# A change to a kernel

A Trainium2 kernel in raw Bass. Each change is traced through the code before it is run; then its result is given, and at the end why.

## The inputs

From the reference program:

~~~python
kernel_name = 'mk_metaformer_d1_conv_nchw128_348d61'
_drawn_inputs = setup_inputs
def setup_inputs(seed: int = 0):
    np.random.seed(seed)
    _w = jnp.asarray
    def _rec_inputs():
        import jax
        import jax.numpy as jnp
        _gk = jax.random.key(seed)
        x = -0.000125 + 0.9999 * jax.random.normal(jax.random.fold_in(_gk, 1), (16, 128, 128, 128), jnp.float32)
        return x
    x = _rec_inputs()
    def _L0_conv_setup():
        import jax, jax.numpy as jnp
        import numpy as np
        HEADS = 4
        DIM_HEAD = 32
        DIM = 128
        HIDDEN = HEADS * DIM_HEAD
        key = jax.random.key(seed)
        k1, k2, k3, k4 = jax.random.split(key, 4)
        b, c, h, w = (16, DIM, 128, 128)
        x = jax.random.normal(k1, (b, c, h, w), dtype=jnp.float32)
        w_qkv = jax.random.normal(k2, (HIDDEN * 3, DIM), dtype=jnp.float32) * (1.0 / np.sqrt(DIM))
        w_out = jax.random.normal(k3, (DIM, HIDDEN), dtype=jnp.float32) * (1.0 / np.sqrt(HIDDEN))
        b_out = jax.random.normal(k4, (DIM,), dtype=jnp.float32) * 0.01
        g = jnp.ones((DIM,), dtype=jnp.float32)
        return {'x': x, 'w_qkv': w_qkv, 'w_out': w_out, 'b_out': b_out, 'g': g}
    _L0_conv_all = _L0_conv_setup()
    _L0_conv_in = {k: v for k, v in _L0_conv_all.items() if k in ('w_qkv', 'w_out', 'b_out', 'g', )}
    del _L0_conv_all
    def _L0_ffn_setup():
        import jax, jax.numpy as jnp
        import numpy as np
        BN_EPS = 1e-05
        key = jax.random.key(seed)
        k1, k2, k3 = jax.random.split(key, 3)
        B, T, I, H = (64, 2048, 128, 128)
        x = jax.random.normal(k1, (B, T, I), dtype=jnp.float32)
        W = jax.random.normal(k2, (H, I), dtype=jnp.float32) * (1.0 / np.sqrt(I))
        V = jnp.linalg.qr(jax.random.normal(k3, (H, H), dtype=jnp.float32))[0]
        gamma = jnp.ones((H,), dtype=jnp.float32)
        beta = jnp.zeros((H,), dtype=jnp.float32)
        return {'x': x, 'W': W, 'V': V, 'gamma': gamma, 'beta': beta}
    _L0_ffn_all = _L0_ffn_setup()
    _L0_ffn_in = {k: v for k, v in _L0_ffn_all.items() if k in ('W', 'V', 'gamma', 'beta', )}
    del _L0_ffn_all
    return {
        "x": x,
        "L0_conv_w_qkv": _L0_conv_in["w_qkv"],
        "L0_conv_w_out": _L0_conv_in["w_out"],
        "L0_conv_b_out": _L0_conv_in["b_out"],
        "L0_conv_g": _L0_conv_in["g"],
        "L0_ffn_W": _L0_ffn_in["W"],
        "L0_ffn_V": _L0_ffn_in["V"],
        "L0_ffn_gamma": _L0_ffn_in["gamma"],
        "L0_ffn_beta": _L0_ffn_in["beta"],
    }
def setup_inputs(seed=0):
    import zlib
    import numpy as np
    out = dict(_drawn_inputs(seed))
    spreads = {'L0_conv_g': (1.0, 0.2), 'L0_ffn_gamma': (1.0, 0.6), 'L0_ffn_beta': (0.0, 0.556)}
    factors = {'L0_conv_w_qkv': 8.0, 'L0_conv_w_out': 8.0}
    for name, (base, spread) in spreads.items():
        noise = np.random.default_rng([zlib.crc32(name.encode()), seed]).standard_normal(out[name].shape)
        drawn = base * np.exp(spread * noise) if base else spread * noise
        out[name] = jnp.asarray(drawn.astype(out[name].dtype))
    for name, factor in factors.items():
        out[name] = (out[name] * factor).astype(out[name].dtype)
    return out
~~~

## The kernel

This version passes the check below. Parts that the changes do not touch are left out, as marked.

~~~python
import numpy as np
import concourse.bass as bass
from concourse import mybir
from contextlib import ExitStack
F32 = mybir.dt.float32
BF16 = mybir.dt.bfloat16
I32 = mybir.dt.int32
ALU = mybir.AluOpType
ACT = mybir.ActivationFunctionType
AX = mybir.AxisListType.X
C = 128
HEADS = 4
DH = C // HEADS
CH = 512
TL = CH // 128
SEG = 1024
SG = 4
ST = CH // SG
T = 64
GS = 4
NG = T // GS
WARM = NG // 2
RING = 2
CONTRACT = 1.01
HEAD = 8
FIRST = 16
D = 7
def build(nc, x, w_qkv, w_out, b_out, g, W, V, gamma, beta, out):
    B, _, N = x.shape
    NC = N // CH
    J = N // SEG
    NB = SEG // T
    COLS = B * J
    CC = COLS // 2
    XP = 1
    IPM = SEG // ST
    TOK = B * N
    assert J % SG == 0 and IPM % 4 == 0 and ST % T == 0 and SG % XP == 0 and NB % 2 == 0 and CC * GS <= 512
    assert 3 * NG <= C and WARM % 2 == 0
    assert NC > FIRST + 8 and NC % 8 == 0 and B >= 4 and B % 2 == 0
    x1_s = nc.dram_tensor("x1_scratch", (NB, C, COLS, T), F32).ap()
    r_s = nc.dram_tensor("r_scratch", (3, NB, XP, T, COLS // XP), BF16).ap()
    x_v = x.rearrange("b c (m s n) -> b c m s n", s=SG, n=SEG)
    with ExitStack() as ctx:
        def sem(name):
            return ctx.enter_context(nc.semaphore(name))
        def sb(name, shape, dt=F32, stack=ctx):
            return stack.enter_context(nc.sbuf_tensor(name, shape, dt))
        bank = [ctx.enter_context(nc.psum_tensor(f"bank{i}", [C, 512], F32)) for i in range(8)]
        ident = sb("ident", [C, C])
        VT = sb("VT", [C, C])
        WzT = sb("WzT", [C, C])
        zbias = sb("zbias", [C, 1])
        r_all = sb("r_all", [C, TOK // C])
        pick = sb("pick", [C, NG, C], BF16)
        r_t = [sb(f"r_t{p}", [C, XP, GS, COLS // XP], BF16) for p in range(2)]
        y = [sb(f"y{c}", [C, RING, GS, CC]) for c in range(2)]
        y_start = [sb(f"y_start{c}", [C, CC]) for c in range(2)]
        n_sweeps = sb("n_sweeps", [1, 1], I32)
        w_in, ident_ok = sem("w_in"), sem("ident_ok")
        wT_ps, cert = sem("wT_ps"), sem("cert")
        wT_sb, setup, setup_pool, dve_chain = (sem(s) for s in ("wT_sb", "setup", "setup_pool", "dve_chain"))
# ... lines 63 to 72 left out
        q_in = [sem(f"q_in{i}") for i in range(4)]
        o_ps, o_sq, o_sum, o_var, o_rstd, o_nrm, on_ps, x1_sb, x1T_ps, s_bn, s_mv, s_var, s_rstd, gram_ps, s_kept, thT_sb = (
            sem(s) for s in ("o_ps", "o_sq", "o_sum", "o_var", "o_rstd", "o_nrm", "on_ps", "x1_sb", "x1T_ps", "s_bn", "s_mv", "s_var",
                             "s_rstd", "gram_ps", "s_kept", "thT_sb"))
        W_mid, qkv_mid = sem("W_mid"), sem("qkv_mid")
        x1_st = [sem(f"x1_st{i}") for i in range(4)]
        r_perm, r_split, r_st, r_zero, pick_ok = (sem(s) for s in ("r_perm", "r_split", "r_st", "r_zero", "pick_ok"))
        bn_c, bn_ps, bn_var, bn_veps, bn_rstd, bn_w, bn_wps, bn_done = (
            sem(s) for s in ("bn_c", "bn_ps", "bn_var", "bn_veps", "bn_rstd", "bn_w", "bn_wps", "bn_done"))
        settled = {e.engine: sem(f"settled_{n}") for n, e in (("sp", nc.sync), ("pool", nc.gpsimd), ("dve", nc.vector))}
        r_in = [sem(f"r_in{p}") for p in range(2)]
        x1_in = [sem(f"x1_in{p}") for p in range(2)]
        out_st = [sem(f"out_st{p}") for p in range(2)]
        start_ok = [sem(f"start_ok{c}") for c in range(2)]
        r_ps = [sem(f"r_ps{c}") for c in range(2)]
        th_ok = [sem(f"th_ok{c}") for c in range(2)]
        z_done = [sem(f"z_done{c}") for c in range(2)]
        pre_ps = [sem(f"pre_ps{c}") for c in range(2)]
        y_sb = [sem(f"y_sb{c}") for c in range(2)]
        slot_free = [sem(f"slot_free{c}") for c in range(2)]
        a = ExitStack()
        def sa(name, shape, dt=F32):
            return sb(name, shape, dt, a)
        wqkv_in = sa("wqkv_in", [C, 3, C])
# ... lines 97 to 104 left out
        WT = sa("WT", [C, C])
        head_mask = sa("head_mask", [C, C])
        tmp = sa("tmp", [C, C])
        small = sa("small", [C, 16])
        cert_row = sa("cert_row", [1, 4])
        minus_half = sa("minus_half", [C, TL])
        veps = sa("veps", [C, 3, TL])
        zeros = sa("zeros", [C, 2 * (C + 1)])
        rP = sa("rP", [C, IPM, COLS])
        rS = sa("rS", [C, 3, IPM, COLS], BF16)
        cov = sa("cov", [C, C + 1])
        Wz = sa("Wz", [C, C])
        xin = sa("xin", [C, 4, CH])
        bn6 = sa("bn6", [C, TL, 6])
        mv = sa("mv", [C, 2, TL, 2])
        rstd = sa("rstd", [C, 2, TL])
# ... lines 121 to 128 left out
        GT = sa("GT", [C, C])
        ctxT = sa("ctxT", [C, C])
        MT = sa("MT", [C, C])
# ... lines 132 to 154 left out
        def settle(eng):
            eng.sem_inc(settled[eng.engine], 1)
        class Step:
            def __init__(self, b, s, k=None, last=B):
                self.b, self.s, self.k, self.last = b, s, k, last
            def has(self, lag):
                if not isinstance(self.b, int):
                    assert 2 * NC + self.s >= lag
                    return True
                n, end = self.b * NC + self.s - lag, (B if lag < NC else self.last) * NC
                if self.k is not None:
                    assert (0 <= n) == (0 <= n + NC - 1 - self.s) and (n < end) == (n + NC - 1 - self.s < end)
                return 0 <= n < end
            def upto(self, lag):
                return self.b * NC + (0 if self.k is None else self.k * 4) + self.s - lag + 1
            def slot(self, lag, ring):
                return (self.s - lag) % ring
            def in_slot(self, lag, ring):
                return self.b * (NC // ring) + (0 if self.k is None else self.k * (4 // ring)) + (self.s - lag) // ring + 1
            def in_image(self, lag):
                return (self.s - lag) % NC if self.k is None else self.k * 4 + (self.s - lag)
            def at(self, s):
                return self.k is None and self.s == s and (not isinstance(self.b, int) or 1 <= self.b <= B)
        A2 = NC + D
        TAIL = D + 5
        class Tail(Step):
            def __init__(self, s, k=None):
                super().__init__(B - 1, s, k)
            def has(self, lag):
                if self.k is not None:
                    assert lag <= self.s < self.s + NC - HEAD
                return 0 <= self.s - lag < NC
        def images(eng, step, tail):
            def image(b, first):
                for s in range(first):
                    step(Step(b, s, None, B - 1))
                with eng.Fori(0, (NC - first) // 4) as k:
                    for s in range(first, first + 4):
                        step(Step(b, s, k, B - 1))
            image(0, FIRST)
            image(1, FIRST)
            with eng.Fori(2, B - 1) as b:
                image(b, HEAD)
            image(B - 1, FIRST)
            for s in range(D):
                step(Step(B, s, None, B - 1))
            for s in range(HEAD):
                if s < 5:
                    step(Step(B, D + s, None, B - 1))
                tail(Tail(s))
            with eng.Fori(0, (NC - HEAD) // 4) as k:
                for s in range(HEAD, HEAD + 4):
                    tail(Tail(s, k))
            for s in range(NC, NC + 6):
                tail(Tail(s))
        def store_r(eng, half):
            dst = r_s.rearrange("e (i k) x t q -> e k t i (x q)", k=ST // T)
            for e in range(3):
                eng.wait_ge(r_split, e + 1)
                for k in range(half, ST // T, 2):
                    eng.dma_start(dst[e, k], rS[k * T:(k + 1) * T, e]).then_inc(r_st, 16)
        a.close()
        x1_t = [sb("x1_t0", [C, COLS, T])]
        if COLS * T < 10240:
            sb("gap", [C, 10240 - COLS * T])
        x1_t.append(sb("x1_t1", [C, COLS, T]))
        th_t = [sb(f"th_t{c}", [C, 2, GS, CC]) for c in range(2)]
        z_b = [[bank[1], bank[2]], [bank[3], bank[4]]]
        r_b = [bank[5], bank[6]]
        out_v = out.rearrange("b c (j k t) -> k c b j t", k=NB, t=T)
        SWEEP = NB * NG
        y0 = [yb[:].rearrange("p (x b j) -> p x b j", x=XP, j=J // XP) for yb in y_start]
        def load_x1(sp, blk, p):
            sp.dma_start(x1_t[p][:], x1_s[bass.ds(blk, 1)].rearrange("o c s t -> (o c) s t")).then_inc(x1_in[p], 16)
        def scan_dma(sp):
            def load_r(blk, p):
                src = r_s[:, bass.ds(blk, 1)].rearrange("e o x (g u) q -> e g (o x) (u q)", u=GS)
                for e in range(3):
                    sp.dma_start(r_t[p][e * NG:(e + 1) * NG].rearrange("g x u q -> g x (u q)"), src[e]).then_inc(r_in[p], 16)
            sp.wait_ge(bn_done, 1)
            sp.wait_ge(r_zero, 2)
            load_r(NB - 1, 1)
            sweeps = sp.value_load(n_sweeps[0:1, 0:1], min_val=1, max_val=J)
            with sp.Fori(0, sweeps) as w:
                def loads(blk, p, used, stored):
                    if used is not None:
                        for c in range(2):
                            sp.wait_ge(th_ok[c], used)
                            settle(sp)
                    load_r(blk, p)
                    if stored is not None:
                        sp.wait_ge(out_st[p], stored)
                        settle(sp)
                    load_x1(sp, blk, p)
                def store(blk, p):
                    for c in range(2):
                        sp.wait_ge(slot_free[c], w * SWEEP + blk * NG + NG + RING)
                        settle(sp)
                    src = x1_t[p][:].rearrange("c (b j) t -> c b j t", j=J)
                    for b in range(B):
                        sp.dma_start(out_v[bass.ds(blk, 1), :, b].rearrange("o c j t -> (o c) j t"), src[:, b]).then_inc(out_st[p], 16)
                stores = w * (NB // 2)
                loads(0, 0, None, None)
                loads(1, 1, w * SWEEP + WARM, None)
                with sp.Fori(0, (NB - 2) // 2) as k:
                    for p in range(2):
                        store(2 * k + p, p)
                        loads(2 * k + 2 + p, p, w * SWEEP + WARM + (2 * k + p + 1) * NG, (stores + k + 1) * 16 * B)
                for p in range(2):
                    store(NB - 2 + p, p)
                for p in range(2):
                    sp.wait_ge(out_st[p], (stores + NB // 2) * 16 * B)
                    settle(sp)
        def scan_tensor(pe):
            def block_steps(group, p, loaded, start, ahead, skip=0):
                n = NG - skip
                def r_piece(g, c):
                    q, h = (p, g + skip) if g < n else (1 - p, g - n)
                    if g in (0, n) and c == 0:
                        pe.wait_ge(r_in[q], 48 * (loaded if q == p else loaded + 1 - p))
                    if not isinstance(group, int) or group + g > 0:
                        pe.wait_ge(th_ok[c], group + g)
                    pe.matmul(r_b[c][:, 0:GS * CC], pick[:, h], r_t[q][:, :, :, c * (CC // XP):(c + 1) * (CC // XP)]
                              .rearrange("e x u q -> e u x q"), start=True, stop=True).then_inc(r_ps[c], 1)
                def z_piece(g, u, c):
                    if u == 0:
                        pe.wait_ge(th_ok[c], group + g + 1)
                    i = pe.matmul(z_b[c][g % 2][:, u * CC:(u + 1) * CC], WzT[:], th_t[c][:, g % 2, u, :],
                                  start=(u == 0), stop=False, skip_group_check=True)
                    if u == GS - 1:
                        i.then_inc(z_done[c], 1)
                if start is not None:
                    for g in range(2):
                        for c in range(2):
                            r_piece(g, c)
                        if g == 0:
                            for u in range(GS):
                                for c in range(2):
                                    z_piece(0, u, c)
                for g in range(n):
                    for u in range(GS):
                        for c in range(2):
                            if g == 0 and u == 0 and start is not None:
                                pe.wait_ge(start_ok[c], start)
                                last = y_start[c][:]
                            else:
                                pe.wait_ge(y_sb[c], (group + g) * GS + u)
                                last = y[c][:, (g if u else g - 1) % RING, (u - 1) % GS, :]
                            pe.matmul(z_b[c][g % 2][:, u * CC:(u + 1) * CC], VT[:], last, start=False, stop=(u == GS - 1),
                                      skip_group_check=True).then_inc(pre_ps[c], 1)
                            if g + 1 < n:
                                z_piece(g + 1, u, c)
                            if u == 1 and (g + 2 < n or ahead and g + 2 == n):
                                r_piece(g + 2, c)
                if ahead:
                    for u in range(GS):
                        for c in range(2):
                            z_piece(n, u, c)
                    for c in range(2):
                        r_piece(n + 1, c)
            block_steps(0, 1, 1, 1, False, NG - WARM)
            sweeps = pe.value_load(n_sweeps[0:1, 0:1], min_val=1, max_val=J)
            with pe.Fori(0, sweeps) as w:
                half = w * (NB // 2)
                first = w * SWEEP + WARM
                block_steps(first, 0, half + 1, w + 2, True)
                with pe.Fori(0, NB // 2 - 1) as k:
                    for i in range(2):
                        block_steps(first + (2 * k + 1 + i) * NG, 1 - i, half + k + 2, None, True)
                block_steps(first + (NB - 1) * NG, 1, half + NB // 2 + 1, None, False)
        def scan_scalar(act):
            def block_steps(group, used, n=NG):
                for g in range(n):
                    for u in range(GS):
                        for c in range(2):
                            act.wait_ge(pre_ps[c], (group + g) * GS + u + 1)
                            if u == 0 and used is not None:
                                act.wait_ge(slot_free[c], used + g + 1)
                            act.activation(y[c][:, g % RING, u, :], z_b[c][g % 2][:, u * CC:(u + 1) * CC], ACT.Sigmoid,
                                           bias=zbias[:]).then_inc(y_sb[c], 1)
            act.wait_ge(bn_done, 1)
            block_steps(0, None, WARM)
            sweeps = act.value_load(n_sweeps[0:1, 0:1], min_val=1, max_val=J)
            with act.Fori(0, sweeps) as w:
                with act.Fori(0, NB) as k:
                    block_steps(w * SWEEP + k * NG + WARM, w * SWEEP + k * NG)
        def scan_vector(dve):
            def block_steps(group, p, loaded, first, ahead, skip=0):
                n = NG - skip
                def scale(g, c):
                    q, h = (p, g + skip) if g < n else (1 - p, g - n)
                    if g in (0, n) and c == 0:
                        dve.wait_ge(x1_in[q], 16 * (loaded if q == p else loaded + 1 - p))
                    dve.wait_ge(r_ps[c], group + g + 1)
                    if not isinstance(group, int) or group + g > 1:
                        dve.wait_ge(z_done[c], group + g - 1)
                    dve.tensor_tensor(th_t[c][:, g % 2].rearrange("p u (x q) -> p u x q", x=XP),
                                      x1_t[q][:, c * CC:(c + 1) * CC, h * GS:(h + 1) * GS].rearrange("p (q x) u -> p u x q", x=XP),
                                      r_b[c][:, 0:GS * CC].rearrange("p (u x q) -> p u x q", u=GS, x=XP),
                                      ALU.mult).then_inc(th_ok[c], 1)
                if first:
                    for g in range(2):
                        for c in range(2):
                            scale(g, c)
                for g in range(n):
                    if g + 2 < n or ahead and g == n - 1:
                        for c in range(2):
                            scale(min(g + 2, n), c)
                if ahead:
                    for c in range(2):
                        scale(n + 1, c)
            for c in range(2):
                dve.memset(y_start[c][:], 0.0).then_inc(start_ok[c], 1)
                dve.sem_inc(slot_free[c], RING)
            block_steps(0, 1, 1, True, False, NG - WARM)
            sweeps = dve.value_load(n_sweeps[0:1, 0:1], min_val=1, max_val=J)
            with dve.Fori(0, sweeps) as w:
                half = w * (NB // 2)
                start = w * SWEEP + WARM
                for c in range(2):
                    dve.wait_ge(y_sb[c], start * GS)
                    ends = y[c][:, RING - 1, GS - 1, :].rearrange("p (x b j) -> p x b j", x=XP, j=J // XP)
                    for x in range(1, XP):
                        dve.tensor_copy(y0[c][:, x], ends[:, x - 1])
                    dve.tensor_copy(y0[c][:, 0, :, 1:J // XP], ends[:, XP - 1, :, 0:J // XP - 1]).then_inc(start_ok[c], 1)
                block_steps(start, 0, half + 1, True, True)
                with dve.Fori(0, NB // 2 - 1) as k:
                    for i in range(2):
                        block_steps(start + (2 * k + 1 + i) * NG, 1 - i, half + k + 2, False, True)
                block_steps(start + (NB - 1) * NG, 1, half + NB // 2 + 1, False, False)
        def scan_pool(pool):
            def block_adds(group, p):
                for g in range(NG):
                    for c in range(2):
                        pool.wait_ge(y_sb[c], (group + g + 1) * GS)
                        dst = x1_t[p][:, c * CC:(c + 1) * CC, g * GS:(g + 1) * GS].rearrange("p (q x) u -> p q x u", x=XP)
                        pool.tensor_tensor(dst, dst, y[c][:, g % RING, :, :].rearrange("p u (x q) -> p q x u", x=XP),
# ... lines 392 to 400 left out
        def _(sp):
# ... lines 402 to 412 left out
            def load_a1(b, c):
                sp.dma_start(xin[:, c % 4, :].rearrange("c (s n) -> c s n", n=ST), chunk(b, c)).then_inc(x_in[c % 4], 16)
# ... lines 415 to 423 left out
            def of(b, s):
                return (b + s // NC, s % NC)
            def image(b, steps):
                for s in range(steps):
                    S = Step(b, s)
# ... lines 429 to 450 left out
            image(B, NC)
            image(B + 1, TAIL)
            for u in range(4):
                sp.wait_ge(x1_st[u], B * (NC // 4) * 16 * (ST // T))
            sp.wait_ge(gram_ps, B * NC)
            load_x1(sp, NB - 1, 1)
            store_r(sp, 0)
            sp.wait_ge(r_st, 3 * (ST // T) * 16)
            scan_dma(sp)
        @block.tensor
        def _(pe):
            pe.wait_ge(w_in, 8 * 16)
            pe.wait_ge(ident_ok, 1)
            pe.wait_ge(qkv_mid, 1)
            srcs = [wqkv_in[:, 0, :], wqkv_in[:, 1, :], wqkv_in[:, 2, :], wout_in[:]]
            for i, s in enumerate(srcs):
                pe.transpose(bank[1][:, i * C:(i + 1) * C], s, ident[:]).then_inc(wT_ps, 1)
            pe.wait_ge(W_mid, 1)
            for i, s in enumerate([W_in[:], V_in[:]]):
                pe.transpose(bank[2][:, i * C:(i + 1) * C], s, ident[:]).then_inc(wT_ps, 1)
            pe.wait_ge(wT_sb, 6)
            pe.matmul(bank[3][:, 0:C], VT[:], VT[:], start=True, stop=True).then_inc(wT_ps, 1)
            pe.wait_ge(cert, 1)
            pe.transpose(bank[3][0:1, C:2 * C], small[:, 0:1], ident[:]).then_inc(wT_ps, 1)
            pe.matmul(bank[0][:, 0:2 * (C + 1)], zeros[:, 0:C], zeros[:], start=True, stop=False, skip_group_check=True)
            pe.wait_ge(setup, 1)
# ... lines 477 to 575 left out
            def tail(S):
                if S.has(0):
                    pe.wait_ge(q_in[S.slot(0, 4)], 16 * S.in_slot(0, 4))
                    if S.k is None and S.s < 2:
                        pe.wait_ge(m_sb, B)
                        pe.wait_ge(o_nrm, (B - 1) * NC)
                        pe.wait_ge(ek_sb, B * NC)
                    else:
                        pe.wait_ge(o_nrm, S.upto(2))
                    for t in range(TL):
                        i = pe.matmul(o_t[S.slot(0, 2)][:, tile(t)], qin[:, S.slot(0, 4), tile(t)], MT[:], start=True, stop=True)
                    i.then_inc(o_ps, 1)
                if S.has(2):
                    pe.wait_ge(o_nrm, S.upto(2))
                    pe.wait_ge(x1_sb, S.upto(3))
                    if S.k is None and S.s == 2:
                        pe.wait_ge(qh_sb, B * NC)
                    for t in range(TL):
                        i = pe.transpose(oq_b[:, tile(t)], onT[:, S.slot(2, 2), tile(t)], ident[:])
                    i.then_inc(on_ps, 1)
                if S.has(3):
                    pe.wait_ge(x1_sb, S.upto(3))
                    if S.k is None and S.s < 5:
                        pe.wait_ge(thT_sb, (B - 1) * NC)
                    else:
                        pe.wait_ge(thT_sb, S.upto(5))
                    for t in range(TL):
                        i = pe.transpose(x1T_t[S.slot(3, 2)][:, tile(t)], x1o[:, S.slot(3, 4), tile(t)], ident[:])
                    i.then_inc(x1T_ps, 1)
                if S.has(5):
                    pe.wait_ge(thT_sb, S.upto(5))
                    for t in range(TL):
                        i = pe.matmul(gram, thT[:, S.slot(5, 2), t, 0:C], thT[:, S.slot(5, 2), t, :], start=False, stop=False,
                                      skip_group_check=True)
                    i.then_inc(gram_ps, 1)
            images(pe, step, tail)
            pe.wait_ge(bn_c, 1)
            pe.matmul(bank[1][:, 0:C + 1], WT[:], cov[:], start=True, stop=True).then_inc(bn_ps, 1)
            pe.wait_ge(bn_w, 1)
            pe.transpose(bank[2][:, 0:C], Wz[:], ident[:]).then_inc(bn_wps, 1)
            pe.wait_ge(bn_done, 1)
            pe.wait_ge(pick_ok, 4)
            scan_tensor(pe)
        @block.scalar
        def _(act):
            act.wait_ge(wT_ps, 6)
            for i, d in enumerate([WqT[:], WkT[:], WvT[:], WoT[:]]):
                act.copy(d, bank[1][:, i * C:(i + 1) * C]).then_inc(wT_sb, 1)
            for i, d in enumerate([WT[:], VT[:]]):
                act.copy(d, bank[2][:, i * C:(i + 1) * C]).then_inc(wT_sb, 1)
            def step(S):
                if S.has(2):
                    act.wait_ge(xh_ps, S.upto(2))
                    if S.has(4):
                        act.wait_ge(q_ps, S.upto(4))
                    act.copy(xh[:, S.slot(2, 2), :], kx_b[:]).then_inc(xh_sb, 1)
                if S.at(4):
                    act.wait_ge(gT_ps, S.b)
                    act.copy(GT[:], q_b[:, 0:C]).then_inc(gT_sb, 1)
                if S.has(A2):
                    act.wait_ge(o_ps, S.upto(A2))
# ... lines 637 to 680 left out
                if S.has(2):
                    if S.has(6):
                        act.wait_ge(g_res, S.upto(6))
                    a4, p = S.slot(2, 4), S.slot(2, 2)
                    act.activation(alpha[:, a4:a4 + 1], nmax[:, 1 - p:2 - p], ACT.Exp, bias=nmax[:, p:p + 1], scale=-1.0).then_inc(al_sb, 1)
            def tail(S):
                if S.has(5):
                    p = S.slot(5, 2)
                    act.wait_ge(s_rstd, S.upto(5))
                    act.wait_ge(gram_ps, S.upto(7))
                    for t in range(TL):
                        i = act.activation(thT[:, p, t, 0:C], x1T_t[p][:, t * C:(t + 1) * C], ACT.Copy, scale=srstd[:, p, t:t + 1])
                    i.then_inc(thT_sb, 1)
                if S.has(0):
                    p = S.slot(0, 2)
                    act.wait_ge(o_ps, S.upto(0))
                    act.wait_ge(o_sum, S.upto(2))
                    act.activation(sq[:, p, :], o_t[p][:], ACT.Square).then_inc(o_sq, 1)
                if S.has(1):
                    p = S.slot(1, 2)
                    act.wait_ge(o_rstd, S.upto(1))
                    act.wait_ge(on_ps, S.upto(3))
                    for t in range(TL):
                        i = act.activation(onT[:, p, t * C:(t + 1) * C], o_t[p][:, t * C:(t + 1) * C], ACT.Copy,
                                           scale=orstd[:, p, t:t + 1])
                    i.then_inc(o_nrm, 1)
            images(act, step, tail)
            store_r(act, 1)
            scan_scalar(act)
        @block.gpsimd
        def _(pool):
            pool.memset(minus_half[:], -0.5)
            pool.memset(ident[:], 0.0).then_inc(setup_pool, 1)
            pool.wait_ge(setup_pool, 1)
            pool.affine_select(out=ident[:], in_=ident[:], compare_op=ALU.not_equal, fill=1.0, base=0,
                               pattern=[[-1, C]], channel_multiplier=1).then_inc(ident_ok, 1)
            pool.memset(pick[:], 0.0).then_inc(pick_ok, 1)
            for e in range(3):
                pool.wait_ge(pick_ok, e + 1)
                pool.affine_select(out=pick[:], in_=pick[:], compare_op=ALU.not_equal, fill=1.0, base=-NG * e,
                                   pattern=[[-1, NG], [0, C]], channel_multiplier=1).then_inc(pick_ok, 1)
            def step(S):
                if S.has(A2 + 3):
                    p = S.slot(A2 + 3, 2)
                    pool.wait_ge(s_mv, S.upto(A2 + 3))
                    if S.has(A2 + 4):
                        pool.wait_ge(s_rstd, S.upto(A2 + 4))
# ... lines 728 to 734 left out
                if S.has(4):
# ... lines 736 to 738 left out
                    pool.tensor_tensor(qhT[:, S.slot(4, 2), :].rearrange("q (h d) -> q h d", d=DH),
                                       qs[:, S.slot(4, 4), :].rearrange("q (h d) -> q h d", d=DH),
                                       q_inv[:, S.slot(4, 2), :].unsqueeze(2).to_broadcast([C, TL * HEADS, DH]),
                                       ALU.mult).then_inc(q_nrm, 1)
                if S.has(A2):
                    p = S.slot(A2, 2)
# ... lines 745 to 775 left out
            def tail(S):
                if S.has(4):
                    p = S.slot(4, 2)
                    pool.wait_ge(s_mv, S.upto(4))
                    pool.wait_ge(s_rstd, S.upto(5))
                    settle(pool)
                    pool.tensor_scalar(veps[:, 2, :], smv[:, p, :, 1], 1e-5, None, ALU.add).then_inc(s_var, 1)
                    pool.wait_ge(thT_sb, S.upto(6))
                    pool.wait_ge(s_kept, S.upto(6))
                    pool.wait_ge(s_var, S.upto(4))
                    pool.tensor_tensor(srstd[:, p, :], veps[:, 2, :], minus_half[:], ALU.pow).then_inc(s_rstd, 1)
                if S.has(0):
                    p = S.slot(0, 2)
                    pool.wait_ge(o_sum, S.upto(0))
                    pool.wait_ge(o_rstd, S.upto(1))
                    settle(pool)
                    pool.tensor_scalar(veps[:, 1, :], ssq[:, p, :], 1.0 / C, 1e-5, ALU.mult, ALU.add).then_inc(o_var, 1)
                    pool.wait_ge(o_nrm, S.upto(2))
                    pool.wait_ge(o_var, S.upto(0))
                    pool.tensor_tensor(orstd[:, p, :], veps[:, 1, :], minus_half[:], ALU.pow).then_inc(o_rstd, 1)
                if S.has(4):
                    pool.wait_ge(s_rstd, S.upto(4))
                    pool.tensor_copy(r_all[:, bass.ds((S.upto(4) - 1) * TL, TL)], srstd[:, S.slot(4, 2), :]).then_inc(s_kept, 1)
            images(pool, step, tail)
            pool.wait_ge(bn_var, 1)
# ... lines 801 to 806 left out
        def _(dve):
            step_n = [0]
            def chain(ins):
                step_n[0] += 1
                ins.then_inc(dve_chain, 1)
                dve.wait_ge(dve_chain, step_n[0])
            chain(dve.memset(head_mask[:], 0.0))
            for h in range(HEADS):
                dve.memset(head_mask[h * DH:(h + 1) * DH, h * DH:(h + 1) * DH], 1.0)
            dve.memset(zeros[:], 0.0)
            for p in range(2):
                dve.memset(r_t[p][:], 0.0).then_inc(r_zero, 1)
            chain(dve.memset(thT[:, :, :, C:C + 1], 1.0))
            for i in range(4):
                chain(dve.memset(xhT[:, i, :, C:C + 1], 1.0))
            dve.wait_ge(w_in, 8 * 16)
            chain(dve.tensor_reduce(w_mean[:], wqkv_in[:], AX, ALU.add))
            chain(dve.tensor_scalar(w_mean[:], w_mean[:], 1.0 / C, None, ALU.mult))
            dve.tensor_tensor(wqkv_in[:], wqkv_in[:], w_mean[:].unsqueeze(2).to_broadcast([C, 3, C]), ALU.subtract).then_inc(qkv_mid, 1)
            chain(dve.tensor_reduce(small[:, 3:4], b_rows[:], AX, ALU.add))
            chain(dve.tensor_scalar(small[:, 4:5], small[:, 3:4], 1.0 / C, None, ALU.mult))
            chain(dve.tensor_scalar(bias_rows[:], b_rows[:], small[:, 4:5], 1.0 / HEADS, ALU.subtract, ALU.mult))
            chain(dve.tensor_reduce(small[:, 14:15], W_in[:], AX, ALU.add))
            chain(dve.tensor_scalar(small[:, 15:16], small[:, 14:15], 1.0 / C, None, ALU.mult))
            dve.tensor_scalar(W_in[:], W_in[:], small[:, 15:16], None, ALU.subtract).then_inc(W_mid, 1)
            dve.wait_ge(W_mid, 1)
            dve.wait_ge(wT_sb, 6)
# ... lines 834 to 836 left out
            dve.wait_ge(wT_ps, 7)
            dve.tensor_reduce(small[:, 0:1], bank[3][:, 0:C], AX, ALU.add, apply_absolute_value=True).then_inc(cert, 1)
            dve.wait_ge(wT_ps, 8)
            chain(dve.tensor_reduce(cert_row[:, 0:1], bank[3][0:1, C:2 * C], AX, ALU.max))
# ... lines 841 to 947 left out
            def tail(S):
                if S.has(2):
                    u = S.slot(2, 4)
                    dve.wait_ge(on_ps, S.upto(2))
                    dve.wait_ge(x2_in[u], 16 * S.in_slot(2, 4))
                    dve.wait_ge(x1T_ps, S.upto(6))
                    dve.wait_ge(x1_st[u], 16 * (ST // T) * S.in_slot(6, 4))
                    dve.scalar_tensor_tensor(x1o[:, u, :], oq_b[:], cols_in[:, 2:3], x2in[:, u, :], ALU.mult, ALU.add).then_inc(x1_sb, 1)
                if S.has(0):
                    p = S.slot(0, 2)
                    dve.wait_ge(o_sq, S.upto(0))
                    dve.wait_ge(o_var, S.upto(2))
                    dve.tensor_reduce(ssq[:, p, :], sq[:, p, :].rearrange("n (t c) -> n t c", c=C), AX, ALU.add).then_inc(o_sum, 1)
                if S.has(3):
                    p = S.slot(3, 2)
                    dve.wait_ge(x1T_ps, S.upto(3))
                    dve.wait_ge(s_mv, S.upto(4))
                    for t in range(TL):
                        i = dve.bn_stats(s6[:, t, :], x1T_t[p][:, t * C:(t + 1) * C])
                    i.then_inc(s_bn, 1)
                    dve.wait_ge(s_var, S.upto(5))
                    dve.wait_ge(s_bn, S.upto(3))
                    settle(dve)
                    for t in range(TL):
                        i = dve.bn_aggr(smv[:, p, t, :], s6[:, t, :])
                    i.then_inc(s_mv, 1)
            images(dve, step, tail)
            dve.wait_ge(s_kept, B * NC)
            r_from = r_all[:].rearrange("p (q i s) -> p i q s", i=IPM, s=SG)
            r_to = rP[:].rearrange("p i (q s) -> p i q s", s=SG)
            for i in range(IPM):
                dve.tensor_copy(r_to[:, i], r_from[:, i]).then_inc(r_perm, 1)
            dve.wait_ge(r_perm, IPM)
            for e in range(3):
                dve.tensor_copy(rS[:, e], rP[:]).then_inc(r_split, 1)
                dve.wait_ge(r_split, e + 1)
                if e < 2:
                    chain(dve.tensor_tensor(rP[:], rP[:], rS[:, e], ALU.subtract))
            dve.wait_ge(gram_ps, B * NC)
            dve.tensor_scalar(cov[:], gram, 1.0 / TOK, None, ALU.mult).then_inc(bn_c, 1)
            dve.wait_ge(bn_ps, 1)
            chain(dve.tensor_tensor(tmp[:], bank[1][:, 0:C], W_in[:], ALU.mult))
            chain(dve.tensor_reduce(small[:, 6:7], tmp[:], AX, ALU.add))
            chain(dve.tensor_copy(small[:, 7:8], bank[1][:, C:C + 1]))
            chain(dve.tensor_tensor(small[:, 8:9], small[:, 7:8], small[:, 7:8], ALU.mult))
            dve.tensor_tensor(small[:, 9:10], small[:, 6:7], small[:, 8:9], ALU.subtract).then_inc(bn_var, 1)
            dve.wait_ge(bn_rstd, 1)
            chain(dve.tensor_tensor(small[:, 11:12], small[:, 10:11], cols_in[:, 0:1], ALU.mult))
            dve.tensor_scalar(Wz[:], W_in[:], small[:, 11:12], None, ALU.mult).then_inc(bn_w, 1)
            chain(dve.tensor_tensor(small[:, 12:13], small[:, 7:8], small[:, 11:12], ALU.mult))
            chain(dve.tensor_tensor(zbias[:], cols_in[:, 1:2], small[:, 12:13], ALU.subtract))
            dve.wait_ge(bn_wps, 1)
            dve.tensor_copy(WzT[:], bank[2][:, 0:C]).then_inc(bn_done, 1)
            scan_vector(dve)
_INS = ["x", "L0_conv_w_qkv", "L0_conv_w_out", "L0_conv_g", "L0_conv_b_out", "L0_ffn_W", "L0_ffn_V", "L0_ffn_gamma", "L0_ffn_beta"]
def program(nc, shapes):
    t = {n: nc.dram_tensor(f"in_{n}", s, F32, kind="ExternalInput").ap() for n, s in shapes.items()}
    out = nc.dram_tensor("out", shapes["x"], F32, kind="ExternalOutput").ap()
# ... lines 1006 to 1017 left out
~~~

## The check

Each version is built for the chip and then run in the instruction-level simulator with its race detector on. The run must end, and the outputs must be finite and agree with the reference within bounds. A version can fail by a data race, a semaphore race, a deadlock, NaN or inf, wrong values, a read of memory that it has not written, or a refusal by the build. The simulator fills memory that was never written with NaN and refuses most reads of bytes that still belong to an earlier tile.

## Change 1, to the kernel above

~~~diff
--- before.py
+++ after.py
@@ -3,7 +3,6 @@
 from concourse import mybir
 from contextlib import ExitStack
 F32 = mybir.dt.float32
-BF16 = mybir.dt.bfloat16
 I32 = mybir.dt.int32
 ALU = mybir.AluOpType
 ACT = mybir.ActivationFunctionType
@@ -22,6 +21,7 @@
 WARM = NG // 2
 RING = 2
 CONTRACT = 1.01
+Q = 32
 HEAD = 8
 FIRST = 16
 D = 7
@@ -36,10 +36,10 @@
     IPM = SEG // ST
     TOK = B * N
     assert J % SG == 0 and IPM % 4 == 0 and ST % T == 0 and SG % XP == 0 and NB % 2 == 0 and CC * GS <= 512
-    assert 3 * NG <= C and WARM % 2 == 0
+    assert WARM % 2 == 0 and CC % Q == 0 and CC == C and C == 4 * Q and XP == 1
     assert NC > FIRST + 8 and NC % 8 == 0 and B >= 4 and B % 2 == 0
     x1_s = nc.dram_tensor("x1_scratch", (NB, C, COLS, T), F32).ap()
-    r_s = nc.dram_tensor("r_scratch", (3, NB, XP, T, COLS // XP), BF16).ap()
+    r_s = nc.dram_tensor("r_scratch", (NB, Q, COLS // Q, T), F32).ap()
     x_v = x.rearrange("b c (m s n) -> b c m s n", s=SG, n=SEG)
     with ExitStack() as ctx:
         def sem(name):
@@ -52,8 +52,7 @@
         WzT = sb("WzT", [C, C])
         zbias = sb("zbias", [C, 1])
         r_all = sb("r_all", [C, TOK // C])
-        pick = sb("pick", [C, NG, C], BF16)
-        r_t = [sb(f"r_t{p}", [C, XP, GS, COLS // XP], BF16) for p in range(2)]
+        r_t = [sb(f"r_t{p}", [C, COLS // Q, T]) for p in range(2)]
         y = [sb(f"y{c}", [C, RING, GS, CC]) for c in range(2)]
         y_start = [sb(f"y_start{c}", [C, CC]) for c in range(2)]
         n_sweeps = sb("n_sweeps", [1, 1], I32)
@@ -76,7 +75,7 @@
                              "s_rstd", "gram_ps", "s_kept", "thT_sb"))
         W_mid, qkv_mid = sem("W_mid"), sem("qkv_mid")
         x1_st = [sem(f"x1_st{i}") for i in range(4)]
-        r_perm, r_split, r_st, r_zero, pick_ok = (sem(s) for s in ("r_perm", "r_split", "r_st", "r_zero", "pick_ok"))
+        r_perm, rT_ps, rT_sb, r_st = (sem(s) for s in ("r_perm", "rT_ps", "rT_sb", "r_st"))
         bn_c, bn_ps, bn_var, bn_veps, bn_rstd, bn_w, bn_wps, bn_done = (
             sem(s) for s in ("bn_c", "bn_ps", "bn_var", "bn_veps", "bn_rstd", "bn_w", "bn_wps", "bn_done"))
         settled = {e.engine: sem(f"settled_{n}") for n, e in (("sp", nc.sync), ("pool", nc.gpsimd), ("dve", nc.vector))}
@@ -84,7 +83,7 @@
         x1_in = [sem(f"x1_in{p}") for p in range(2)]
         out_st = [sem(f"out_st{p}") for p in range(2)]
         start_ok = [sem(f"start_ok{c}") for c in range(2)]
-        r_ps = [sem(f"r_ps{c}") for c in range(2)]
+        r_wide = [sem(f"r_wide{c}") for c in range(2)]
         th_ok = [sem(f"th_ok{c}") for c in range(2)]
         z_done = [sem(f"z_done{c}") for c in range(2)]
         pre_ps = [sem(f"pre_ps{c}") for c in range(2)]
@@ -110,8 +109,8 @@
         minus_half = sa("minus_half", [C, TL])
         veps = sa("veps", [C, 3, TL])
         zeros = sa("zeros", [C, 2 * (C + 1)])
-        rP = sa("rP", [C, IPM, COLS])
-        rS = sa("rS", [C, 3, IPM, COLS], BF16)
+        rP = sa("rP", [C, 2, IPM, CC])
+        rT = sa("rT", [C, 2, SEG])
         cov = sa("cov", [C, C + 1])
         Wz = sa("Wz", [C, C])
         xin = sa("xin", [C, 4, CH])
@@ -207,12 +206,11 @@
                     tail(Tail(s, k))
             for s in range(NC, NC + 6):
                 tail(Tail(s))
+        r_banks = [[bank[3], bank[4]], [bank[6], bank[7]]]
         def store_r(eng, half):
-            dst = r_s.rearrange("e (i k) x t q -> e k t i (x q)", k=ST // T)
-            for e in range(3):
-                eng.wait_ge(r_split, e + 1)
-                for k in range(half, ST // T, 2):
-                    eng.dma_start(dst[e, k], rS[k * T:(k + 1) * T, e]).then_inc(r_st, 16)
+            for i in range(C // Q):
+                dst = r_s[:, :, half * (CC // Q) + i, :].rearrange("k q t -> q k t")
+                eng.dma_start(dst, rT[i * Q:(i + 1) * Q, half].rearrange("q (k t) -> q k t", t=T)).then_inc(r_st, 16)
         a.close()
         x1_t = [sb("x1_t0", [C, COLS, T])]
         if COLS * T < 10240:
@@ -220,7 +218,7 @@
         x1_t.append(sb("x1_t1", [C, COLS, T]))
         th_t = [sb(f"th_t{c}", [C, 2, GS, CC]) for c in range(2)]
         z_b = [[bank[1], bank[2]], [bank[3], bank[4]]]
-        r_b = [bank[5], bank[6]]
+        r_b = [[bank[5], bank[0]], [bank[6], bank[7]]]
         out_v = out.rearrange("b c (j k t) -> k c b j t", k=NB, t=T)
         SWEEP = NB * NG
         y0 = [yb[:].rearrange("p (x b j) -> p x b j", x=XP, j=J // XP) for yb in y_start]
@@ -228,11 +226,9 @@
             sp.dma_start(x1_t[p][:], x1_s[bass.ds(blk, 1)].rearrange("o c s t -> (o c) s t")).then_inc(x1_in[p], 16)
         def scan_dma(sp):
             def load_r(blk, p):
-                src = r_s[:, bass.ds(blk, 1)].rearrange("e o x (g u) q -> e g (o x) (u q)", u=GS)
-                for e in range(3):
-                    sp.dma_start(r_t[p][e * NG:(e + 1) * NG].rearrange("g x u q -> g x (u q)"), src[e]).then_inc(r_in[p], 16)
+                for i in range(C // Q):
+                    sp.dma_start(r_t[p][i * Q:(i + 1) * Q], r_s[bass.ds(blk, 1)].rearrange("o q i t -> (o q) i t")).then_inc(r_in[p], 16)
             sp.wait_ge(bn_done, 1)
-            sp.wait_ge(r_zero, 2)
             load_r(NB - 1, 1)
             sweeps = sp.value_load(n_sweeps[0:1, 0:1], min_val=1, max_val=J)
             with sp.Fori(0, sweeps) as w:
@@ -266,16 +262,7 @@
                     sp.wait_ge(out_st[p], (stores + NB // 2) * 16 * B)
                     settle(sp)
         def scan_tensor(pe):
-            def block_steps(group, p, loaded, start, ahead, skip=0):
-                n = NG - skip
-                def r_piece(g, c):
-                    q, h = (p, g + skip) if g < n else (1 - p, g - n)
-                    if g in (0, n) and c == 0:
-                        pe.wait_ge(r_in[q], 48 * (loaded if q == p else loaded + 1 - p))
-                    if not isinstance(group, int) or group + g > 0:
-                        pe.wait_ge(th_ok[c], group + g)
-                    pe.matmul(r_b[c][:, 0:GS * CC], pick[:, h], r_t[q][:, :, :, c * (CC // XP):(c + 1) * (CC // XP)]
-                              .rearrange("e x u q -> e u x q"), start=True, stop=True).then_inc(r_ps[c], 1)
+            def block_steps(group, start, ahead, n=NG):
                 def z_piece(g, u, c):
                     if u == 0:
                         pe.wait_ge(th_ok[c], group + g + 1)
@@ -284,13 +271,9 @@
                     if u == GS - 1:
                         i.then_inc(z_done[c], 1)
                 if start is not None:
-                    for g in range(2):
+                    for u in range(GS):
                         for c in range(2):
-                            r_piece(g, c)
-                        if g == 0:
-                            for u in range(GS):
-                                for c in range(2):
-                                    z_piece(0, u, c)
+                            z_piece(0, u, c)
                 for g in range(n):
                     for u in range(GS):
                         for c in range(2):
@@ -304,24 +287,18 @@
                                       skip_group_check=True).then_inc(pre_ps[c], 1)
                             if g + 1 < n:
                                 z_piece(g + 1, u, c)
-                            if u == 1 and (g + 2 < n or ahead and g + 2 == n):
-                                r_piece(g + 2, c)
                 if ahead:
                     for u in range(GS):
                         for c in range(2):
                             z_piece(n, u, c)
-                    for c in range(2):
-                        r_piece(n + 1, c)
-            block_steps(0, 1, 1, 1, False, NG - WARM)
+            block_steps(0, 1, False, WARM)
             sweeps = pe.value_load(n_sweeps[0:1, 0:1], min_val=1, max_val=J)
             with pe.Fori(0, sweeps) as w:
-                half = w * (NB // 2)
                 first = w * SWEEP + WARM
-                block_steps(first, 0, half + 1, w + 2, True)
-                with pe.Fori(0, NB // 2 - 1) as k:
-                    for i in range(2):
-                        block_steps(first + (2 * k + 1 + i) * NG, 1 - i, half + k + 2, None, True)
-                block_steps(first + (NB - 1) * NG, 1, half + NB // 2 + 1, None, False)
+                block_steps(first, w + 2, True)
+                with pe.Fori(1, NB - 1) as k:
+                    block_steps(first + k * NG, None, True)
+                block_steps(first + (NB - 1) * NG, None, False)
         def scan_scalar(act):
             def block_steps(group, used, n=NG):
                 for g in range(n):
@@ -341,28 +318,41 @@
         def scan_vector(dve):
             def block_steps(group, p, loaded, first, ahead, skip=0):
                 n = NG - skip
+                def widen(g, c):
+                    q, h = (p, g + skip) if g < n else (1 - p, g - n)
+                    if g in (0, n) and c == 0:
+                        dve.wait_ge(r_in[q], 16 * (C // Q) * (loaded if q == p else loaded + 1 - p))
+                    if not isinstance(group, int) or group + g > 1:
+                        dve.wait_ge(th_ok[c], group + g - 1)
+                    dve.transpose(r_b[c][g % 2][:], r_t[q][:, c * (CC // Q):(c + 1) * (CC // Q), h * GS:(h + 1) * GS]
+                                  .rearrange("p i u -> p u i").unsqueeze(3).to_broadcast([C, GS, CC // Q, Q])).then_inc(r_wide[c], 1)
                 def scale(g, c):
                     q, h = (p, g + skip) if g < n else (1 - p, g - n)
                     if g in (0, n) and c == 0:
                         dve.wait_ge(x1_in[q], 16 * (loaded if q == p else loaded + 1 - p))
-                    dve.wait_ge(r_ps[c], group + g + 1)
                     if not isinstance(group, int) or group + g > 1:
                         dve.wait_ge(z_done[c], group + g - 1)
-                    dve.tensor_tensor(th_t[c][:, g % 2].rearrange("p u (x q) -> p u x q", x=XP),
-                                      x1_t[q][:, c * CC:(c + 1) * CC, h * GS:(h + 1) * GS].rearrange("p (q x) u -> p u x q", x=XP),
-                                      r_b[c][:, 0:GS * CC].rearrange("p (u x q) -> p u x q", u=GS, x=XP),
-                                      ALU.mult).then_inc(th_ok[c], 1)
+                    dve.wait_ge(r_wide[c], group + g + 1)
+                    dve.tensor_tensor(th_t[c][:, g % 2], x1_t[q][:, c * CC:(c + 1) * CC, h * GS:(h + 1) * GS].rearrange("p q u -> p u q"),
+                                      r_b[c][g % 2][:].rearrange("p (u q) -> p u q", u=GS), ALU.mult).then_inc(th_ok[c], 1)
+                def turn(g, c):
+                    if c == 0:
+                        widen(g, 1)
+                    elif g + 1 < n or ahead:
+                        widen(g + 1, 0)
+                    scale(g, c)
                 if first:
+                    widen(0, 0)
                     for g in range(2):
                         for c in range(2):
-                            scale(g, c)
-                for g in range(n):
-                    if g + 2 < n or ahead and g == n - 1:
+                            turn(g, c)
+                for g in range(2, n):
+                    for c in range(2):
+                        turn(g, c)
+                if ahead:
+                    for g in range(n, n + 2):
                         for c in range(2):
-                            scale(min(g + 2, n), c)
-                if ahead:
-                    for c in range(2):
-                        scale(n + 1, c)
+                            turn(g, c)
             for c in range(2):
                 dve.memset(y_start[c][:], 0.0).then_inc(start_ok[c], 1)
                 dve.sem_inc(slot_free[c], RING)
@@ -454,8 +444,7 @@
                 sp.wait_ge(x1_st[u], B * (NC // 4) * 16 * (ST // T))
             sp.wait_ge(gram_ps, B * NC)
             load_x1(sp, NB - 1, 1)
-            store_r(sp, 0)
-            sp.wait_ge(r_st, 3 * (ST // T) * 16)
+            sp.wait_ge(r_st, COLS // Q * 16)
             scan_dma(sp)
         @block.tensor
         def _(pe):
@@ -609,12 +598,17 @@
                                       skip_group_check=True)
                     i.then_inc(gram_ps, 1)
             images(pe, step, tail)
+            for half in range(2):
+                pe.wait_ge(r_perm, half + 1)
+                for i in range(IPM):
+                    t = pe.transpose(r_banks[half][i // 4][:, i % 4 * C:(i % 4 + 1) * C], rP[:, half, i, :], ident[:])
+                    if i % 4 == 3:
+                        t.then_inc(rT_ps, 1)
             pe.wait_ge(bn_c, 1)
             pe.matmul(bank[1][:, 0:C + 1], WT[:], cov[:], start=True, stop=True).then_inc(bn_ps, 1)
             pe.wait_ge(bn_w, 1)
             pe.transpose(bank[2][:, 0:C], Wz[:], ident[:]).then_inc(bn_wps, 1)
             pe.wait_ge(bn_done, 1)
-            pe.wait_ge(pick_ok, 4)
             scan_tensor(pe)
         @block.scalar
         def _(act):
@@ -705,7 +699,12 @@
                                            scale=orstd[:, p, t:t + 1])
                     i.then_inc(o_nrm, 1)
             images(act, step, tail)
-            store_r(act, 1)
+            for half in range(2):
+                for i in range(2):
+                    act.wait_ge(rT_ps, 2 * half + i + 1)
+                    act.copy(rT[:, half, i * 512:(i + 1) * 512], r_banks[half][i][:]).then_inc(rT_sb, 1)
+                act.wait_ge(rT_sb, 2 * half + 2)
+                store_r(act, half)
             scan_scalar(act)
         @block.gpsimd
         def _(pool):
@@ -714,11 +713,6 @@
             pool.wait_ge(setup_pool, 1)
             pool.affine_select(out=ident[:], in_=ident[:], compare_op=ALU.not_equal, fill=1.0, base=0,
                                pattern=[[-1, C]], channel_multiplier=1).then_inc(ident_ok, 1)
-            pool.memset(pick[:], 0.0).then_inc(pick_ok, 1)
-            for e in range(3):
-                pool.wait_ge(pick_ok, e + 1)
-                pool.affine_select(out=pick[:], in_=pick[:], compare_op=ALU.not_equal, fill=1.0, base=-NG * e,
-                                   pattern=[[-1, NG], [0, C]], channel_multiplier=1).then_inc(pick_ok, 1)
             def step(S):
                 if S.has(A2 + 3):
                     p = S.slot(A2 + 3, 2)
@@ -814,8 +808,6 @@
             for h in range(HEADS):
                 dve.memset(head_mask[h * DH:(h + 1) * DH, h * DH:(h + 1) * DH], 1.0)
             dve.memset(zeros[:], 0.0)
-            for p in range(2):
-                dve.memset(r_t[p][:], 0.0).then_inc(r_zero, 1)
             chain(dve.memset(thT[:, :, :, C:C + 1], 1.0))
             for i in range(4):
                 chain(dve.memset(xhT[:, i, :, C:C + 1], 1.0))
@@ -973,16 +965,9 @@
                     i.then_inc(s_mv, 1)
             images(dve, step, tail)
             dve.wait_ge(s_kept, B * NC)
-            r_from = r_all[:].rearrange("p (q i s) -> p i q s", i=IPM, s=SG)
-            r_to = rP[:].rearrange("p i (q s) -> p i q s", s=SG)
-            for i in range(IPM):
-                dve.tensor_copy(r_to[:, i], r_from[:, i]).then_inc(r_perm, 1)
-            dve.wait_ge(r_perm, IPM)
-            for e in range(3):
-                dve.tensor_copy(rS[:, e], rP[:]).then_inc(r_split, 1)
-                dve.wait_ge(r_split, e + 1)
-                if e < 2:
-                    chain(dve.tensor_tensor(rP[:], rP[:], rS[:, e], ALU.subtract))
+            r_from = r_all[:].rearrange("p (h q i s) -> p h i q s", h=2, i=IPM, s=SG)
+            for half in range(2):
+                dve.tensor_copy(rP[:, half].rearrange("p i (q s) -> p i q s", s=SG), r_from[:, half]).then_inc(r_perm, 1)
             dve.wait_ge(gram_ps, B * NC)
             dve.tensor_scalar(cov[:], gram, 1.0 / TOK, None, ALU.mult).then_inc(bn_c, 1)
             dve.wait_ge(bn_ps, 1)
~~~

### Trace

1. The diff, in order.
- `BF16` goes and `Q = 32` arrives. The assert now needs CC == C.
- `r_s` becomes fp32 `(NB, Q, COLS // Q, T)`. `pick` goes, and `r_t` becomes `[C, 8, 64]` fp32.
- Semaphores `r_split`, `r_zero`, `pick_ok`, `r_ps` go. `rT_ps`, `rT_sb`, `r_wide` arrive.
- `rP` is reshaped, and `rT` `[C, 2, SEG]` replaces `rS`.
- `r_banks` (3, 4, 6, 7) arrives. `store_r` is rewritten, and `r_b` becomes banks 5, 0, 6, 7.
- `load_r` makes 4 DMAs. The PE loses `r_piece`. The DVE gains `widen` and `turn`.
- The SP waits on `r_st` only. PE transposes, ACT copies and ACT stores replace the split. Two DVE copies replace the permutation.

2. Sizes. B=16 and N=16384 give J=16, COLS=256, CC=128, NB=16, IPM=8, NG=16, WARM=8. CC % 32 is 0 and CC == C == 4·32, so the assert holds for the stated inputs. Whether lines 1006 to 1017 use other shapes is not visible.

3. Space. `pick` took 4096 B per partition. Old `r_t` was 2·2048 B and new is 2·2048 B. `rP` stays 8192 B, and `rT` takes 8192 B against 12288 B for `rS`. Both regions shrink by 4096 B.

4. Is the permutation right? `r_all` splits as (h q i s) with h=2, q=32, i=8, s=4. Column h·128+q·4+s goes to `rP[p, h, i, q·4+s]`, the old order cut in half. The copy has three free dims. It follows `dve.wait_ge(s_kept, B * NC)`, so all of `r_all` is written.

5. Transposes. For half 0, i=0..3 fill bank 3 at 128-column offsets and i=4..7 fill bank 4. Half 1 fills 6 and 7. Each operand is 128×128 fp32, and `rT_ps` reaches 1, 2, 3, 4. ACT waits for `2 * half + i + 1`, which gives the same values. Result: `rT[col, half, i*128+p]`. The old store put partition k·64+t, chunk i into block 2i+k, position i·128+k·64+t, so position i·128+p agrees.

6. Could banks 3, 4, 6, 7 still have readers from the image phase? The PE is past `pe.wait_ge(thT_sb, S.upto(5))` for the final chunk, which covers ACT's reads of `x1T_t`. Its `o_nrm` wait covers the final `o_t` reads. `r_perm` follows `s_kept`, hence the final `s_mv` and the DVE's bn reads. The final `x1_sb` precedes the final x1 transpose, covering `oq_b`. No printed reader remains. The hidden bank aliases belong to stages that finish upstream of these.

7. `store_r`. The destination is `r_s[:, :, half*4+i, :]`, viewed as q k t: 32×16×64. The source is 32 partitions of `rT` with k=16, t=64. Column half·128+i·32+q lands at `[k, q, half*4+i, t]`, and i runs 0..3, so all eight indices are filled. ACT waits `rT_sb` 2, then 4, before issuing, so its own copies have landed. Eight DMAs give 128, and the SP wait is `COLS // Q * 16` = 128, the complete total.

8. Reused bytes. The SP issues `load_x1(sp, NB - 1, 1)` before the stores of `rT` finish. Does `x1_t1` cover `rP` or `rT`? It starts COLS·T·4 = 65536 B into the reopened region. Before `rP` stand wqkv_in (1536 B), WT, head_mask, tmp, small, cert_row, minus_half, veps, zeros and eight hidden lines. `rP` and `rT` add 16384 B. Reaching 65536 would need some 44 KB in those eight lines. The old `rS` stood in the same place with a larger end. The later buffers only move 4 KiB lower relative to the base. Since the hidden sizes cannot be summed, one that stood just above 131072 could enter `x1_t1`; nothing printed indicates a region that large. `x1_t0` is loaded only after `r_st` and `bn_done`, which end all use of `rT`, `rP`, `cov` and `Wz`.

9. `load_r`. Four DMAs write partitions 32i..32i+31 with all 8×64 elements, so every byte of `r_t` is written and removing the zero fill exposes nothing. Each load adds 64. The DVE waits `16 * (C // Q) * loaded` = 64·loaded. The first load of buffer 1 gives 64 for the warm block. Block 1 of sweep 0 needs loaded+1 = 2 on buffer 1, hence 128, which matches.

10. `widen`. Partition 32a+q of `r_t` holds column (i, q). The input is 4×4×32 with the last step 0, 512 elements. A 32×32 block transpose gives out[32a+p, u, i, q] = r[q, i, h·4+u]. Index i·32+q is the column within the half, as `scale` reads it. Is the operand legal? The Trainium skill says VectorE transposes in 32×32 blocks and may write PSUM with 4-byte dtypes; 128 and 512 divide by 32, and fp32 is 4 bytes. Its transpose table lists SBUF as the destination, and whether the builder accepts a flat 2-D output beside a 4-D input is not stated. That stays a residual risk.

11. Run `turn`. Opening: W(0,0); W(0,1) S(0,0); W(1,0) S(0,1); W(1,1) S(1,0); W(2,0) S(1,1). Then g=2 gives W(2,1) S(2,0), and so on. With ahead, g=15 c=1 issues W(16,0), and g=17 c=1 issues W(18,0), which is the next block's W(2,0). That block begins at turn(2,0) with W(2,1), so nothing is repeated or skipped. Without ahead, the last turn has no widen, and the next opening issues W(0,0). `r_wide[c]` counts each group once, and `scale` waits group+g+1.

12. Can `widen` block itself? W(2,0) waits `th_ok[0]` ≥ group+1, raised by S(0,0) earlier. The wait also closes overwriting of `r_b[c][g % 2]`. Groups begin at 0, 8, 24, ..., all even, so parity survives. W(16,0) carries the `r_in` wait for the other buffer. Its load needs `th_ok` only through the block before the current one, which has finished.

13. Is `r_t` overwritten early? The SP waits for both `th_ok[c]` at `used`, meaning all scales of that block, each after its `r_wide` wait. Lookahead reads only the other buffer. At sweep start, `loads(0, 0, None, None)` follows the preceding sweep's final `slot_free` waits. Closed.

14. First DVE writes in the scan. W(0,0) waits `r_in[1]`; behind it stand `r_st` = 128, all ACT copies and the PE transposes. Banks 6 and 7 are therefore free. Bank 0 held gram: `cov` was read by the DVE and followed by `bn_ps`, and PE accumulation ended before `gram_ps` reached B·NC. PE writes to banks 3 and 4 wait `th_ok`, behind the same chain.

15. PE without `r_piece`. `z_piece(0)` waits `th_ok` group+1. `z_piece(1)` at g=0 of a sweep's first block follows `start_ok`, which follows the final `y_sb` before that sweep. `S(2)` waits `z_done` 1, supplied by `z_piece(0)`. S(17) waits for group 16's z, issued in the ahead part from S(16). No cycle. In the scan, DVE banks 0, 5, 6, 7 and z banks 1 to 4 are disjoint.

16. Removed names. No printed use of `pick`, `rS`, `BF16`, `r_zero` or `r_ps` remains; the hidden lines cannot be read. Exactness: fp32 now goes through transposes instead of three bf16 pieces, so values should not worsen.

17. Weighing. No printed access is unordered and every count matches. The riskiest access is the step-0 DVE transpose into PSUM, closed for ordering by `dve.wait_ge(r_wide[c], group + g + 1)` and the `th_ok` wait. Builder acceptance is the main residue, ahead of the hidden layout. The forecast is a pass.

Verdict before the run: it passes the check (chance of passing: 77 in 100).

### Result

The version passed the check. It also gave the right result on a Trainium2 chip.

## Why change 1 passed

A near version deadlocked:

~~~text
DeadlockException: Deadlock detected!
simulate(): machine quiescent with 20 timeline(s) still parked — deadlock:
  Core 0: DVE waits for an instruction of its own.
  The program has branches, so an instruction said to be still to come may never run.
  Core 0: DVE is stuck at I-19849 (TensorTensor, kernel.py:336): r_wide0 (Sem201) is 26 and must be >= 27. DVE I-19602 (StreamTranspose, kernel.py:327) adds 1 on each pass of its loop, and DVE is stuck in that loop at I-19849; 60 more instructions would add to it.
[cut]
~~~

From that version to this one:

~~~diff
--- before.py
+++ after.py
@@ -339,5 +339,5 @@
                     if c == 0:
                         widen(g, 1)
-                    elif g + 1 < n or ahead and g + 1 < n + 2:
+                    elif g + 1 < n or ahead:
                         widen(g + 1, 0)
                     scale(g, c)
~~~

The easiest place to break is the hand-over of one widened group between DVE blocks. `turn(g, 0)` issues only `widen(g, 1)`, so half 0 of each group must be issued one turn earlier. A block that does not open with `first` starts at g=2 with `widen(2, 1)` and `scale(2, 0)`. The previous block must therefore already have issued `widen(n + 2, 0)`. `elif g + 1 < n or ahead:` does this at g=17, c=1, with n=16.

The near version's `ahead and g + 1 < n + 2` is false there, since 18 < 18 fails. Counts for `r_wide0`: the warm block gives 8, and the first full block gives groups 0 to 17, making 26. The next block starts at group 24, and its `scale(2, 0)` waits for 24+2+1 = 27. The message prints exactly this: "r_wide0 (Sem201) is 26 and must be >= 27". The DVE waits at a TensorTensor for a StreamTranspose of its own that stands later in its queue.

The deciding rule comes from the code and the message: an engine cannot wait for an increment that only its own later instruction supplies. In the passing version W(18,0) waits for `th_ok[0]` of group+17, which S(16,0) has already supplied, so the extra widen cannot block.

The trace in hindsight. The forecast was right. Step 11 decided it: it found that "g=17 c=1 issues W(18,0), which is the next block's W(2,0)", the very instruction that the near version lacks. Step 14 is false in "`cov` was read by the DVE": the DVE reads `gram` and writes `cov`, and the PE reads `cov`. Step 15 is false in "S(17) waits for group 16's z": it waits for `z_done` of group+16, which the z of g=15 supplies, issued during g=14. Neither changes the finding. Steps 6 and 8 rested partly on left-out lines. The result settles step 10's doubt about builder acceptance of the transpose into PSUM, and no trouble from the hidden layout showed in either run.

To carry over. When a software-pipelined loop issues one half of a group a turn early, count the semaphore across each block boundary and check that the last turn of one block issues exactly what the first turn of the next one waits for.
